# A change to a kernel

A Trainium2 kernel in raw Bass. Each change is traced through the code before it is run; then its result is given, and at the end why.

## The inputs

From the reference program:

~~~python
kernel_name = 'mk_macaron_d1_jaxref_r8_5b4eb3'
~~~

The reference program's inputs, by name, type and shape:

~~~text
L0_attn_u: float32 [8, 512, 128]
L0_attn_W_in: float32 [296, 128]
L0_attn_conv_w: float32 [160, 1, 4]
L0_attn_conv_b: float32 [160]
L0_attn_dt_bias: float32 [8]
L0_attn_A_log: float32 [8]
L0_attn_Dskip: float32 [8]
L0_attn_ln_w: float32 [256]
L0_attn_ln_b: float32 [256]
L0_attn_W_out: float32 [128, 256]
L0_ffn_router_w: float32 [128, 8]
L0_ffn_router_b: float32 [8]
L0_ffn_routed_w1: float32 [8, 128, 64]
L0_ffn_routed_w3: float32 [8, 128, 64]
L0_ffn_routed_w2: float32 [8, 64, 128]
L0_ffn_shared_w1: float32 [2, 128, 64]
L0_ffn_shared_w3: float32 [2, 128, 64]
L0_ffn_shared_w2: float32 [2, 64, 128]
~~~

## The kernel

This version passes the check below. Parts that the changes do not touch are left out, as marked.

~~~python
import concourse.bass as bass
from concourse import mybir
from contextlib import ExitStack
F32 = mybir.dt.float32
F32R = mybir.dt.float32r
BF16 = mybir.dt.bfloat16
ALU = mybir.AluOpType
ACT = mybir.ActivationFunctionType
AX = mybir.AxisListType
P = 128
B, L, D = 8, 512, 128
SEQ_TILES = L // P
TILES = B * SEQ_TILES
E, H, SHARED, TOP = 8, 64, 2, 2
PAIRS = (E + SHARED) // 2
EPS = 1e-5
HEADS, HDIM, STATE, TAPS = 8, 16, 16, 4
CHUNK = 32
BLOCKS = P // CHUNK
CHUNKS = L // CHUNK
HALF = HEADS * HDIM
HGROUPS = HEADS // BLOCKS
# ... lines 23 to 25 left out
        self.engine, self.sem, self.base, self.most, self.n = engine, sem, base, most, 0
# ... lines 27 to 49 left out
class Norm:
    def __init__(self, nc, R, ctx, tag):
        def sb(name, shape):
            return [ctx.enter_context(nc.sbuf_tensor(f"{tag}_{name}{p}", shape, F32)) for p in range(2)]
        self.X, self.mhalf, self.settled = R["X"], R["mhalf"], R["settled"]
# ... lines 55 to 57 left out
        self.own, self.ve_ready, self.rstd_ready, self.xn_ready = (
            ctx.enter_context(nc.semaphore(f"{tag}_{n}")) for n in ("norm_own", "ve_ready", "rstd_ready", "xn_ready"))
    def x(self, s, t):
        return self.X[:, bass.ds(s * SEQ_TILES + t, 1), :]
    def stats(self, dve, s):
        for t in range(SEQ_TILES):
            i = dve.bn_stats(self.stats_of[:, t, :], self.x(s, t))
        i.then_inc(self.own, 1)
    def moments(self, dve, s, p, tiles=range(SEQ_TILES)):
        for t in tiles:
            if t == 0:
                dve.wait_ge(self.own, s * 2 + 1)
                settle(dve, self.settled)
            i = dve.bn_aggr(self.mv[p][:, t, :], self.stats_of[:, t, :])
            if t == SEQ_TILES - 1:
                i.then_inc(self.own, 1)
    def variance(self, dve, s, p):
        dve.wait_ge(self.own, s * 2 + 2)
        dve.tensor_scalar(self.ve[p][:, :], self.mv[p][:, :, 1], EPS, None, ALU.add).then_inc(self.ve_ready, 1)
    def power(self, pool, s, p):
        pool.wait_ge(self.ve_ready, s + 1)
        pool.tensor_tensor(self.rstd[p][:, :], self.ve[p][:, :], self.mhalf, ALU.pow).then_inc(self.rstd_ready, 1)
# ... lines 80 to 87 left out
    def first_moments(self, dve):
        for s in range(2):
            self.stats(dve, s)
            self.moments(dve, s, s)
            self.variance(dve, s, s)
    def first_apply(self, dve):
        for s in range(2):
            self.apply(dve, s, s)
def ffn_phase(nc, tag, R, ins, norm, next_norm, load_x, store_x, weights=None):
    X, ident = R["X"], R["ident"]
    with ExitStack() as ctx:
        def sb(name, shape, dt=F32):
            return ctx.enter_context(nc.sbuf_tensor(f"{tag}_{name}", shape, dt))
        def sem(name):
            return ctx.enter_context(nc.semaphore(f"{tag}_{name}"))
        xn, xn_ready = norm.xn, norm.xn_ready
        xh = [sb(f"xh{p}", [P, L], F32R) for p in range(2)]
        xl = [sb(f"xl{p}", [P, L], F32R) for p in range(2)]
        biased, eq = sb("biased", [P, SEQ_TILES, E]), sb("eq", [P, SEQ_TILES, E])
        key = sb("key", [P, SEQ_TILES, E])
# ... lines 108 to 129 left out
        bc_ready, h_ready, hh_ready, hl_ready = sem("bc_ready"), sem("h_ready"), sem("hh_ready"), sem("hl_ready")
# ... lines 131 to 138 left out
        def hidden_written(engine, s, c):
            if c == 0:
                engine.wait_ge(prod_ready, chunk(s, 0) + 1 + CREDIT[prod_ready])
            else:
                engine.wait_ge(h_ready, s * ROUTED + c)
        loading = Loading(nc, R, ins, ctx) if load_x else None
        block = ctx.enter_context(nc.Block())
        @block.sync
        def _(sp):
            if load_x:
                loading.sync(sp)
                weights.sync(sp)
            if store_x:
                for s in range(B):
                    sp.wait_ge(x_done, s + 1 + CREDIT[x_done])
                    sp.dma_start(R["out_dram"][s], X[:, s * SEQ_TILES:(s + 1) * SEQ_TILES, :])\
                        .then_inc(stored, 16)
                sp.wait_ge(stored, 16 * B)
        @block.gpsimd
        def _(pool):
# ... lines 159 to 161 left out
            def low_part(s, c):
                pool.wait_ge(hh_ready, chunk(s, c) + 1)
                pool.tensor_tensor(hl[c][:, :], h[c][:, :], hh[c][:, :], ALU.subtract).then_inc(hl_ready, 1)
            pool.sem_inc(hl_ready, CREDIT[hl_ready])
            if load_x:
                pool.wait_ge(loading.core_in, 16)
                norm.power(pool, 0, 0)
                norm.power(pool, 1, 1)
                loading.pool_router(pool)
                loading.pool_up(pool)
            softmax_power(0)
            if load_x:
                loading.pool_down(pool)
            def step(s, p, first, last):
                if not first:
                    low_part(s - 1, 4)
                low_part(s, 0)
# ... lines 179 to 193 stand in the diff
                act.wait_ge(xT_ready, s + 1)
                act.activation(xh[p][:, :], PT[:, :], ACT.Copy).then_inc(xh_ready, 1)
            def gates_out(s, p):
                act.wait_ge(gTp_ready, s + 1)
                act.activation(gT[p][:, :], PB[0:GROWS, :], ACT.Copy).then_inc(gT_ready, 1)
# ... lines 199 to 203 left out
            def high_part(s, c):
                hidden_written(act, s, c)
                act.wait_ge(down_done, chunk(s, c) + 1 - PAIRS + CREDIT[down_done])
                act.activation(hh[c][:, :], h[c][:, :], ACT.Copy).then_inc(hh_ready, 1)
            def out_copy(s):
                act.wait_ge(down_done, chunk(s, PAIRS) + CREDIT[down_done])
                act.wait_ge(back_ready, s + CREDIT[back_ready])
                act.activation(oT[:, :], PD[:, :], ACT.Copy).then_inc(oT_ready, 1)
            act.sem_inc(oT_ready, CREDIT[oT_ready])
            if load_x:
                loading.scalar_loads(act)
                loading.scalar_router(act)
            x_high(0, 0)
            if load_x:
# ... lines 218 to 228 stand in the diff
                high_part(s, 1)
                if not first:
# ... lines 231 to 239 left out
        def _(dve):
# ... lines 241 to 244 left out
            class Gates:
# ... lines 246 to 275 left out
                def weights(self):
# ... lines 277 to 292 left out
            def product(s, p, c):
                n, b = chunk(s, c), buf(p, c)
                dve.wait_ge(sil_ready, n + 1)
                if c == 0:
                    dve.wait_ge(hl_ready, n + 1 - PAIRS + CREDIT[hl_ready])
                out = h[0] if c == 0 else pr[b]
                dve.tensor_tensor(out[:, :], sil[b][:, :], PU[b][:, :], ALU.mult).then_inc(prod_ready, 1)
            def gated(s, p, c):
                n, b = chunk(s, c), buf(p, c)
                dve.wait_ge(prod_ready, n + 1 + CREDIT[prod_ready])
                dve.wait_ge(bc_ready, s * ROUTED + c)
                dve.wait_ge(hl_ready, n + 1 - PAIRS + CREDIT[hl_ready])
                dve.tensor_tensor(h[c][:, :], pr[b][:, :], PB[:, :], ALU.mult).then_inc(h_ready, 1)
            def residual(s):
                dve.wait_ge(back_ready, s + 1 + CREDIT[back_ready])
                seq = X[:, bass.ds(s * SEQ_TILES, SEQ_TILES), :]
                dve.tensor_tensor(seq, seq, PT[:, :].rearrange("p (t d) -> p t d", d=D), ALU.add).then_inc(x_done, 1)
            for one_sem in (prod_ready, x_done):
                dve.sem_inc(one_sem, CREDIT[one_sem])
            if load_x:
                dve.memset(X[:, TILES:, :], 0.0)
                weights.clear(dve)
                for s in range(2):
                    dve.wait_ge(loading.x_loaded[s], 16)
                    norm.stats(dve, s)
                    if s:
                        norm.apply(dve, 0, 0)
                    norm.moments(dve, s, s)
                    norm.variance(dve, s, s)
            x_low(0, 0)
            if load_x:
                dve.wait_ge(loading.core_in, 16)
                dve.wait_ge(loading.router_in, 32)
            g = Gates(0, 0)
            g.logits()
            g.largest(0)
            if load_x:
                norm.apply(dve, 1, 1, [0])
            g.equal(0)
            if load_x:
                norm.apply(dve, 1, 1, [1])
            g.order()
            if load_x:
                norm.apply(dve, 1, 1, [2])
            g.first_of()
            if load_x:
                norm.apply(dve, 1, 1, [3])
            g.mark(0)
            g.remove()
            g.largest(1)
# ... lines 343 to 347 left out
            g.denominator()
            g.weights()
            g.parts()
            g.place()
            if load_x:
                for s in range(2, B):
# ... lines 354 to 368 stand in the diff
                product(s, p, 0)
                norm.stats(dve, s + 2)
# ... lines 371 to 400 left out
                g.weights()
                gated(s, p, 4)
# ... lines 403 to 410 stand in the diff
            def four(out, src, done):
# ... lines 412 to 426 left out
            def gates_turn(s, p):
                pe.wait_ge(spots_ready, s + 1)
                four(lambda cols: PB[0:GROWS, cols], lambda t: spots[p][:, t, :], gTp_ready)
# ... lines 430 to 443 left out
            def down(s, c):
# ... lines 445 to 448 left out
                split_mm(pe, PD[:, :], R["wd_hi"][:, cols], R["wd_lo"][:, cols], hh[c][:, :], hl[c][:, :],
                         c == 0, c == PAIRS - 1).then_inc(down_done, 1)
            def back(s):
                pe.wait_ge(oT_ready, s + 1 + CREDIT[oT_ready])
                four(lambda cols: PT[:, cols], lambda t: oT[:, t * P:(t + 1) * P], back_ready)
            for one_sem in (down_done, back_ready):
                pe.sem_inc(one_sem, CREDIT[one_sem])
            if load_x:
                pe.wait_ge(loading.core_in, 16)
            pe.wait_ge(xn_ready, 1)
            four(lambda cols: PT[:, cols], lambda t: xn[0][:, t, :], xT_ready)
            if load_x:
                pe.wait_ge(loading.router_split, 1)
            router(0, 0)
            if load_x:
# ... lines 464 to 470 stand in the diff
                elif not last:
                    x_turn(s + 1, 1 - p)
# ... lines 473 to 478 stand in the diff
                gates_spread(s, p, 1)
                if not first:
# ... lines 481 to 530 left out
def allocate(nc, R, ins, ctx):
    def sb(name, shape, dt=F32):
        return ctx.enter_context(nc.sbuf_tensor(name, shape, dt))
    NU = PAIRS * P
    R["settled"] = ctx.enter_context(nc.semaphore("settled"))
    R["X"] = sb("X", [P, TILES + SEQ_TILES, D])
    R["const"] = sb("const", [P, ins["constants"].shape[1]])
    for name, (at, n) in CONSTANTS.items():
        R[name] = R["const"][:, at:at + n]
# ... lines 540 to 543 left out
        R[name] = sb(name, shape, dt)
    R["bank"] = [ctx.enter_context(nc.psum_tensor(f"bank{k}", [P, 512], F32)) for k in range(8)]
class Loading:
    def __init__(self, nc, R, ins, ctx):
        NU = PAIRS * P
        self.R, self.ins = R, ins
        self.wg, self.wu, self.wd, self.wd_half = (
            ctx.enter_context(nc.sbuf_tensor(f"{n}_in", [P, NU], F32)) for n in ("wg", "wu", "wd", "wd_half"))
        (self.core_in, self.const_in, self.router_in, self.wg_in, self.wu_in, self.wd_in, self.hi_ready, self.halved,
         self.router_split, self.up_split, self.down_split, self.gates_spreader) = (
            ctx.enter_context(nc.semaphore(n)) for n in (
                "core_in", "const_in", "router_in", "wg_in", "wu_in", "wd_in", "hi_ready", "halved", "router_split",
                "up_split", "down_split", "gates_spreader"))
        self.x_loaded = [ctx.enter_context(nc.semaphore(f"x_loaded{s}")) for s in range(B)]
        self.x_dram = ins["L0_attn_u"].rearrange("b (t p) d -> b p t d", p=P)
    def load_x(self, sp, s):
        sp.dma_start(self.R["X"][:, s * SEQ_TILES:(s + 1) * SEQ_TILES, :], self.x_dram[s]).then_inc(self.x_loaded[s], 16)
    def sync(self, sp):
        self.load_x(sp, 0)
        self.load_x(sp, 1)
        for w, which, loaded in ((self.wg, "w1", self.wg_in), (self.wu, "w3", self.wu_in)):
            v = w[:, :].rearrange("p (e h) -> p e h", h=H)
            sp.dma_start(v[:, 0:SHARED, :], self.ins[f"L0_ffn_shared_{which}"].rearrange("e d h -> d e h")).then_inc(loaded, 16)
            sp.dma_start(v[:, SHARED:, :], self.ins[f"L0_ffn_routed_{which}"].rearrange("e d h -> d e h")).then_inc(loaded, 16)
        for s in range(2, B):
            self.load_x(sp, s)
    def scalar_loads(self, act):
        R, ins = self.R, self.ins
# ... lines 572 to 582 left out
        R = self.R
# ... lines 584 to 606 left out
class MambaWeights:
    def __init__(self, nc, R, ins, ctx):
# ... lines 609 to 611 left out
        def tmp(name, shape, dt=F32):
            return ctx.enter_context(nc.sbuf_tensor(name, shape, dt))
        def sems(names):
            return [ctx.enter_context(nc.semaphore(n)) for n in names.split()]
        self.R, self.ins = R, ins
# ... lines 617 to 626 left out
        sb("cb_x", [P, 1])
        sb("cb_bc", [P, 1])
        self.rz, self.rx, self.rbc, self.rdt = tmp("rz", [P, D]), tmp("rx", [P, D]), tmp("rbc", [P, D]), tmp("rdt", [HEADS, D])
        self.cw_x, self.cw_bc = tmp("cw_x", [P, TAPS]), tmp("cw_bc", [P, TAPS])
        self.tx, self.tbc = tmp("tx", [P, TAPS, D]), tmp("tbc", [P, TAPS, D])
        self.wo_rows, self.wo_raw, self.wo, self.wo_z = (
            tmp("wo_rows", [P, 2 * D]), tmp("wo_raw", [P, 2 * D]), tmp("wo", [P, 2 * D]), tmp("wo_z", [P, D]))
        self.share, self.lnb_cols = tmp("share", [P, P]), tmp("lnb_cols", [P, 2, P])
        self.lnw, self.lnb = tmp("lnw", [P, 2]), tmp("lnb", [P, 2])
        self.alog, self.dskip, self.dcol, self.dcol8 = (
# ... lines 637 to 647 stand in the diff
        dve.memset(self.R["cb_bc"][:, :], 0.0).then_inc(self.cleared, 1)
        dve.memset(self.share[:, :], 1.0 / (2 * HALF))
    def sync(self, sp):
        R, ins = self.R, self.ins
# ... lines 652 to 657 left out
        loads = [(self.wo_rows[:, :], ins["L0_attn_W_out"]), (self.rz[:, :], W_in[0:HALF, :]),
# ... lines 659 to 666 left out
        small = [(self.alog[:, :], row(ins["L0_attn_A_log"])), (self.dskip[:, :], row(ins["L0_attn_Dskip"])),
# ... lines 668 to 671 left out
        self.loads = 16 * len(loads), 16 * len(small)
        sp.wait_ge(self.cleared, 3)
        for dst, src in loads:
# ... lines 675 to 691 stand in the diff
        act.activation(self.alog[:, :], self.alog[:, :], ACT.Exp).then_inc(self.rate_exp, 1)
        act.wait_ge(self.dt_turned, 1)
        act.activation(self.R["wdt_parts"][:, 0:HEADS], self.dt_bank[:, 0:HEADS], ACT.Copy).then_inc(self.dt_high, 1)
    def scalar_conv(self, act):
        act.wait_ge(self.x_turned, 1)
        act.activation(self.R["wx_hi"][:, :], self.x_bank[:, :], ACT.Copy).then_inc(self.x_high, 1)
        act.wait_ge(self.bc_turned, 1)
# ... lines 699 to 705 stand in the diff
        dve.wait_ge(self.dt_high, 1)
        dve.tensor_tensor(self.R["wdt_parts"][:, HEADS:2 * HEADS], self.dt_bank[:, 0:HEADS],
                          self.R["wdt_parts"][:, 0:HEADS], ALU.subtract).then_inc(self.dt_split, 1)
    def vector_out(self, dve):
        dve.wait_ge(self.wo_turned, 1)
        dve.tensor_copy(self.wo_raw[:, :], self.wo_bank[:, 0:2 * D]).then_inc(self.raw_ready, 1)
        dve.wait_ge(self.raw_ready, 1)
# ... lines 713 to 715 left out
        i.then_inc(self.wo_ready, 1)
    def vector_conv(self, dve):
# ... lines 718 to 724 stand in the diff
        dve.tensor_tensor(self.R["wo_y"][:, :], self.wo[:, 0:D], self.mean_bank[:, 0:D], ALU.subtract)
# ... lines 726 to 732 stand in the diff
        pe.transpose(self.dt_bank[:, 0:HEADS], self.rdt[:, :], ident[0:HEADS, 0:HEADS]).then_inc(self.dt_turned, 1)
# ... lines 734 to 736 left out
        for t in range(TAPS):
            i = pe.transpose(self.x_bank[:, t * P:(t + 1) * P], self.tx[:, t, :], ident)
        i.then_inc(self.x_turned, 1)
# ... lines 740 to 747 stand in the diff
        for j in range(2):
            i = pe.matmul(self.mean_bank[:, D:2 * D], self.lnb_cols[:, j, :], self.wo_raw[:, j * D:(j + 1) * D],
                          start=(j == 0), stop=(j == 1))
# ... lines 751 to 757 stand in the diff
        def sb(name, shape, dt=F32):
            return ctx.enter_context(nc.sbuf_tensor(f"m_{name}", shape, dt))
        def sems(names):
            return [ctx.enter_context(nc.semaphore(f"m_{n}")) for n in names.split()]
        TH = SEQ_TILES * HEADS
        NC = BLOCKS * STATE
        PAD = TAPS - 1
        xn, xn_ready = norm.xn, norm.xn_ready
        xh = [sb(f"xh{p}", [P, PAD + L], F32R) for p in range(2)]
        xl = [sb(f"xl{p}", [P, PAD + L], F32R) for p in range(2)]
# ... lines 768 to 773 left out
        carry = sb("carry", [P, STATE, CHUNKS])
        xc, Cc, Bc = sb("xc", [P, L]), sb("Cc", [NC, L]), sb("Bc", [STATE, L])
        xdt, xdec = sb("xdt", [P, L]), sb("xdec", [P, L])
        XB = sb("XB", [P, SEQ_TILES, BLOCKS, HGROUPS, BLOCKS * HDIM])
# ... lines 778 to 781 left out
        after_chunk, state = sb("after_chunk", [P, STATE, CHUNKS]), sb("state", [P, CHUNKS, STATE])
# ... lines 783 to 789 left out
        PXT, PX, PBT, PST = bk[3], bk[3], bk[3], bk[3]
        PSTT, PYO, PBC, PGR = bk[4], bk[4], bk[4], bk[4]
# ... lines 792 to 800 left out
        (xh_ready, exp_ready, decay_ready, carry_ready, xc_ready, cb_ready, e0_ready, e1_ready, states_copied,
         xb_act, yT_ready) = act_sems = sems(
            "xh_ready exp_ready decay_ready carry_ready xc_ready cb_ready e0_ready e1_ready states_copied xb_act yT_ready")
        (xl_ready, neg_ready, at_ready, ab_ready, totx_ready, xdt_ready, xdec_ready, xb_dve,
         bm_ready, gm_ready, m0_ready, m1_ready, scan_done, yo_ready, yz_ready, ve2_ready, zstats_done,
         x_done) = dve_sems = sems(
            "xl_ready neg_ready at_ready ab_ready totx_ready xdt_ready xdec_ready xb_dve "
# ... lines 808 to 814 stand in the diff
                engine.sem_inc(one, 1)
        def now(engine, *which):
            s, which = which[-1], which[:-1]
            for one in which:
                engine.wait_ge(one, s + 2)
        def before(engine, *which):
            s, which = which[-1], which[:-1]
            for one in which:
                engine.wait_ge(one, s + 1)
# ... lines 824 to 827 left out
        def spread_block(engine, c, b):
            src = xdt[c * CHUNK:(c + 1) * CHUNK, :].rearrange("p (t g b k) -> p t g b k", t=SEQ_TILES, g=HGROUPS,
                                                              b=BLOCKS)[:, :, :, b, :]
            return XB[b * CHUNK:(b + 1) * CHUNK, :, c, :, b * HDIM:(b + 1) * HDIM], src
        block = ctx.enter_context(nc.Block())
# ... lines 833 to 838 stand in the diff
            def spread_decays(s):
# ... lines 840 to 877 left out
        def _(act):
# ... lines 879 to 888 left out
            def carries(s):
                before(act, scan_done, s)
                act.activation(carry[:, :, 1:], PS[:, 257:256 + CHUNKS].rearrange("p (o c) -> p o c", o=1)
                               .to_broadcast([P, STATE, CHUNKS - 1]), ACT.Exp).then_inc(carry_ready, 1)
            def states_copy(s):
                now(act, stt_ready, s)
                before(act, yoff_ready, s)
                act.activation(STs[:, :], PSTT[0:NC, :], ACT.Copy).then_inc(states_copied, 1)
            def y_copy(s):
# ... lines 898 to 907 stand in the diff
                carries(s)
                if not first:
# ... lines 910 to 912 left out
                for g, (seg, m, done) in enumerate(((seg0_ready, m0_ready, e0_ready), (seg1_ready, m1_ready, e1_ready))):
                    now(act, seg, s)
                    before(act, m, s)
# ... lines 916 to 931 stand in the diff
                        dst, src = spread_block(act, c, b)
                        i = act.activation(dst, src, ACT.Copy)
                i.then_inc(xb_act, 1)
            run_steps(act, step)
            states_copy(B - 1)
            y_copy(B - 1)
# ... lines 938 to 949 stand in the diff
                return a[:, :].rearrange("p (h o) -> p h o", o=HDIM)
            def x_low(s, p):
                now(dve, xh_ready, s)
                dve.tensor_tensor(xl[p][:, PAD:], PXT[:, :], xh[p][:, PAD:], ALU.subtract).then_inc(xl_ready, 1)
# ... lines 954 to 1040 left out
            def residual(s):
                now(dve, o_ready, s)
                now(dve, rstd2_ready, s)
                now(dve, bias_added, s)
                for t in range(SEQ_TILES):
                    seq = X[:, bass.ds(s * SEQ_TILES + t, 1), :].rearrange("p o d -> p (o d)")
                    at_col = (t % 2) * 2 * D + HALF
# ... lines 1048 to 1053 stand in the diff
            weights.vector_centre(dve)
            g = TimeSteps(0, 0)
# ... lines 1056 to 1071 left out
            def step(s, p, first, last):
                back = not first
                ahead = not last
# ... lines 1075 to 1130 left out
                dve.tensor_tensor(Bm[:, :, :, :],
# ... lines 1132 to 1134 left out
                                  .to_broadcast([P, SEQ_TILES, BLOCKS, STATE]), ALU.mult).then_inc(bm_ready, 1)
                now(dve, g_ready, s)
                before(dve, g_spread, s)
                dve.tensor_tensor(Gm[:, :, :], tiles(PG, P),
# ... lines 1139 to 1144 stand in the diff
                        i = dve.tensor_copy(dst, src)
# ... lines 1146 to 1151 left out
                dve.tensor_tensor_scan(after_chunk[:, :, :].rearrange("p n c -> p (n c)"),
                                       carry[:, :, :].rearrange("p n c -> p (n c)"), PST[:, 0:STATE * CHUNKS],
                                       0.0, ALU.mult, ALU.add).then_inc(scan_done, 1)
                decayed(s, 1, e1_ready, m1_ready)
# ... lines 1156 to 1172 stand in the diff
            starts(pe, pe_sems)
            def four(out, src, ident, done):
                for t in range(SEQ_TILES):
                    i = pe.transpose(out(t), src(t), ident)
# ... lines 1177 to 1184 stand in the diff
                before(pe, carry_ready, s)
# ... lines 1186 to 1203 left out
            def conv(out, w, p, done):
                for k in range(TAPS):
                    i = split_mm(pe, out, R[f"{w}_hi"][:, tile(k)], R[f"{w}_lo"][:, tile(k)], xh[p][:, k:k + L],
                                 xl[p][:, k:k + L], k == 0, k == TAPS - 1)
                i.then_inc(done, 1)
# ... lines 1209 to 1233 left out
                four(lambda t: PYT[:, tile(t)], lambda t: y[:, tile(t)], R["ident"], yt_ready)
# ... lines 1235 to 1241 left out
            def z_and_output(s, p):
                before(pe, x_done, s)
                for t in range(SEQ_TILES):
                    tt = slice(PAD + t * P, PAD + (t + 1) * P)
                    out = PZ[t // 2][:, (t % 2) * 2 * D:(t % 2 + 1) * 2 * D]
                    pe.matmul(out, xh[p][:, tt], R["wz_hi"][:, :], start=(t % 2 == 0), stop=False, skip_group_check=True)
# ... lines 1248 to 1259 stand in the diff
                if not first:
# ... lines 1261 to 1263 left out
                if first:
                    pe.wait_ge(weights.weights_ready, 1)
                segments(s)
                if not first:
# ... lines 1268 to 1279 stand in the diff
                now(pe, e0_ready, s)
                four(lambda t: PXCT[:, tile(t)], lambda t: xc[:, tile(t)], R["ident"], xt_ready)
# ... lines 1282 to 1318 left out
                i.then_inc(y_ready, 1)
# ... lines 1320 to 1322 left out
            y_turn(B - 1)
            output(B - 1)
def program(nc, ins, out):
    with ExitStack() as ctx:
        R = {}
        out_dram = out.rearrange("b (t p) d -> b p t d", p=P)
        R["out_dram"] = [out_dram[s] for s in range(B)]
        allocate(nc, R, ins, ctx)
        norms = [Norm(nc, R, ctx, tag) for tag in ("ffn1", "mamba", "ffn2")]
        with ExitStack() as mamba_ctx:
            weights = MambaWeights(nc, R, ins, mamba_ctx)
            ffn_phase(nc, "ffn1", R, ins, norms[0], norms[1], True, False, weights)
            mamba_phase(nc, R, norms[1], norms[2], weights)
        ffn_phase(nc, "ffn2", R, ins, norms[2], None, False, True)
def kernel(**inputs):
    import numpy as np
    import concourse.bacc as bacc
    from concourse.bass_utils import run_bass_kernel_spmd
# ... lines 1341 to 1343 left out
    ins = {name: nc.dram_tensor(name, a.shape, mybir.dt.from_np(a.dtype), kind="ExternalInput").ap()
# ... lines 1345 to 1348 left out
~~~

## The check

Each version is built for the chip and then run in the instruction-level simulator with its race detector on. The run must end, and the outputs must be finite and agree with the reference within bounds. A version can fail by a data race, a semaphore race, a deadlock, NaN or inf, wrong values, a read of memory that it has not written, or a refusal by the build. The simulator fills memory that was never written with NaN and refuses most reads of bytes that still belong to an earlier tile. The race detector takes semaphore waits and drains, with what follows from them, as order. Queue order serves between TensorE's matmuls and transposes, except in the row-tile case below; on another engine it does not order a compute instruction's write after an earlier compute instruction's read, whatever the distance. It also counts as data races, when nothing orders them, two engines on one PSUM bank and 32-partition quadrant, reads included; two matmuls from different row tiles of one tiling mode into one bank and quadrant; and two Pool instructions in which different Q7 cores both read or both write the same 16 partitions, the cores being counted from each operand's start partition. A wait on an engine's compute instruction covers its earlier compute instructions. Most reads of SBUF or PSUM bytes last written under another tensor's name are refused, padding included.

## Change 1, to the kernel above

~~~diff
--- before.py
+++ after.py
@@ -179,15 +179,18 @@
                 if not last:
                     norm.power(pool, s + 2, p)
                 low_part(s, 1)
+                if last and next_norm:
+                    next_norm.power(pool, 0, 0)
                 low_part(s, 2)
                 if not last:
                     softmax_power(s + 1)
+                if last and next_norm:
+                    next_norm.power(pool, 1, 1)
                 low_part(s, 3)
+                if last and weights:
+                    weights.taps(pool)
             run_steps(pool, step)
             low_part(B - 1, 4)
-            if next_norm:
-                for s in range(2):
-                    next_norm.power(pool, s, s)
         @block.scalar
         def _(act):
             def x_high(s, p):
@@ -218,11 +221,14 @@
                 loading.scalar_weights(act)
             def step(s, p, first, last):
                 silu(s, p, 0)
-                gates_out(s, p)
+                if not first:
+                    gates_out(s, p)
                 if not last:
                     x_high(s + 1, 1 - p)
                 if not first:
                     high_part(s - 1, 4)
+                if first:
+                    gates_out(s, p)
                 silu(s, p, 1)
                 high_part(s, 0)
                 silu(s, p, 2)
@@ -354,15 +360,29 @@
                     dve.wait_ge(loading.x_loaded[s], 16)
             def step(s, p, first, last):
                 if last:
+                    ahead = next_norm is not None
                     product(s, p, 0)
-                    if next_norm:
-                        next_norm.first_moments(dve)
-                    for c in range(1, PAIRS):
-                        product(s, p, c)
-                        gated(s, p, c)
-                        if c == 3:
-                            residual(s - 1)
-                    if next_norm:
+                    if ahead:
+                        next_norm.stats(dve, 0)
+                    product(s, p, 1)
+                    if ahead:
+                        next_norm.moments(dve, 0, 0)
+                    gated(s, p, 1)
+                    if ahead:
+                        next_norm.variance(dve, 0, 0)
+                        next_norm.stats(dve, 1)
+                    product(s, p, 2)
+                    if ahead:
+                        next_norm.moments(dve, 1, 1)
+                    gated(s, p, 2)
+                    if ahead:
+                        next_norm.variance(dve, 1, 1)
+                    product(s, p, 3)
+                    residual(s - 1)
+                    gated(s, p, 3)
+                    product(s, p, 4)
+                    gated(s, p, 4)
+                    if ahead:
                         next_norm.first_apply(dve)
                     return
                 g = Gates(s + 1, 1 - p)
@@ -403,8 +423,6 @@
                 g.parts()
                 g.place()
             run_steps(dve, step)
-            if weights:
-                weights.taps(dve)
             residual(B - 1)
         @block.tensor
         def _(pe):
@@ -464,7 +482,8 @@
                 pe.wait_ge(loading.up_split, 2)
             def step(s, p, first, last):
                 up(s, p, 0)
-                gates_turn(s, p)
+                if not first:
+                    gates_turn(s, p)
                 if first:
                     pe.wait_ge(xn_ready, 2)
                     four(lambda cols: PT[:, cols], lambda t: xn[1][:, t, :], xT_ready)
@@ -473,6 +492,8 @@
                 if not first:
                     down(s - 1, 2)
                 up(s, p, 1)
+                if first:
+                    gates_turn(s, p)
                 if first and load_x:
                     pe.wait_ge(loading.gates_spreader, 1)
                     pe.wait_ge(loading.down_split, 1)
@@ -637,11 +658,11 @@
             tmp("alog", [P, HEADS]), tmp("dskip", [P, HEADS]), tmp("dcol", [P, 1]), tmp("dcol8", [P, HEADS]))
         (self.cleared, self.rows_in, self.small, self.own_skip, self.dt_turned, self.dt_high, self.dt_split, self.x_turned,
          self.bc_turned, self.wo_turned, self.x_high, self.bc_high, self.z_high, self.raw_ready, self.wo_ready,
-         self.mean_ready, self.wo_z_ready, self.z_turned, self.rate_exp, self.weights_ready, self.rate_ready) = sems(
+         self.mean_ready, self.wo_z_ready, self.z_turned, self.rate_exp, self.weights_ready, self.rate_ready, self.conv_split, self.taps_ready) = sems(
             "cleared rows_in small own_skip dt_turned dt_high dt_split x_turned bc_turned wo_turned x_high bc_high z_high "
-            "raw_ready wo_ready mean_ready wo_z_ready z_turned rate_exp weights_ready rate_ready")
+            "raw_ready wo_ready mean_ready wo_z_ready z_turned rate_exp weights_ready rate_ready conv_split taps_ready")
         bk = R["bank"]
-        self.x_bank, self.bc_bank, self.wo_bank, self.z_bank, self.mean_bank, self.dt_bank = bk[0], bk[2], bk[5], bk[4], bk[6], bk[7]
+        self.x_bank, self.bc_bank, self.wo_bank, self.z_bank, self.mean_bank, self.dt_bank = bk[0], bk[2], bk[5], bk[7], bk[6], bk[7]
     def clear(self, dve):
         dve.memset(self.rbc[:, :], 0.0).then_inc(self.cleared, 1)
         dve.memset(self.cw_bc[:, :], 0.0).then_inc(self.cleared, 1)
@@ -675,17 +696,19 @@
             sp.dma_start(dst, src).then_inc(self.rows_in, 16)
         for dst, src in small:
             sp.dma_start(dst, src).then_inc(self.small, 16)
-    def taps(self, dve):
+    def taps(self, engine):
+        engine.wait_ge(self.rows_in, self.loads[0])
+        for t in range(TAPS):
+            engine.tensor_scalar(self.tx[:, t, :], self.rx[:, :], self.cw_x[:, t:t + 1], None, ALU.mult)
+            i = engine.tensor_scalar(self.tbc[:, t, :], self.rbc[:, :], self.cw_bc[:, t:t + 1], None, ALU.mult)
+        i.then_inc(self.taps_ready, 1)
+    def vector_skip(self, dve):
         R = self.R
-        dve.wait_ge(self.rows_in, self.loads[0])
         dve.wait_ge(self.small, self.loads[1])
         dve.tensor_tensor(self.dcol8[:, :], self.dskip[:, :], R["head_of"], ALU.mult).then_inc(self.own_skip, 1)
-        for t in range(TAPS):
-            dve.tensor_scalar(self.tx[:, t, :], self.rx[:, :], self.cw_x[:, t:t + 1], None, ALU.mult)
-            dve.tensor_scalar(self.tbc[:, t, :], self.rbc[:, :], self.cw_bc[:, t:t + 1], None, ALU.mult)
+        dve.tensor_copy(self.lnb_cols[:, :, :], self.lnb[:, :].rearrange("p (j o) -> p j o", o=1).to_broadcast([P, 2, P]))
         dve.wait_ge(self.own_skip, 1)
         dve.tensor_reduce(self.dcol[:, :], self.dcol8[:, :], AX.X, ALU.add).then_inc(self.own_skip, 1)
-        dve.tensor_copy(self.lnb_cols[:, :, :], self.lnb[:, :].rearrange("p (j o) -> p j o", o=1).to_broadcast([P, 2, P]))
         dve.wait_ge(self.own_skip, 2)
         dve.tensor_scalar(R["skip"][:, :], R["ident"], self.dcol[:, 0:1], None, ALU.mult)
     def scalar_rate(self, act):
@@ -699,7 +722,7 @@
         act.activation(self.R["wbc_hi"][:, :], self.bc_bank[:, :], ACT.Copy).then_inc(self.bc_high, 1)
     def scalar_z(self, act):
         act.wait_ge(self.z_turned, 1)
-        act.activation(self.R["wz_hi"][:, :], self.z_bank[:, 0:P + D], ACT.Copy).then_inc(self.z_high, 1)
+        act.activation(self.R["wz_hi"][:, :], self.z_bank[:, 2 * D:4 * D], ACT.Copy).then_inc(self.z_high, 1)
     def vector_rate(self, dve):
         dve.wait_ge(self.rate_exp, 1)
         dve.tensor_scalar(self.R["decay_rate"][:, :], self.alog[:, :], -1.0, None, ALU.mult).then_inc(self.rate_ready, 1)
@@ -718,7 +741,8 @@
         dve.wait_ge(self.x_high, 1)
         dve.tensor_tensor(self.R["wx_lo"][:, :], self.x_bank[:, :], self.R["wx_hi"][:, :], ALU.subtract)
         dve.wait_ge(self.bc_high, 1)
-        dve.tensor_tensor(self.R["wbc_lo"][:, :], self.bc_bank[:, :], self.R["wbc_hi"][:, :], ALU.subtract)
+        dve.tensor_tensor(self.R["wbc_lo"][:, :], self.bc_bank[:, :], self.R["wbc_hi"][:, :], ALU.subtract)\
+            .then_inc(self.conv_split, 1)
     def vector_centre(self, dve):
         dve.wait_ge(self.mean_ready, 1)
         dve.tensor_tensor(self.wo_z[:, :], self.wo[:, D:2 * D], self.mean_bank[:, 0:D], ALU.subtract).then_inc(self.wo_z_ready, 1)
@@ -726,7 +750,7 @@
         dve.tensor_copy(self.R["out_bias"][:, :], self.mean_bank[:, D:2 * D])
     def vector_z(self, dve):
         dve.wait_ge(self.z_high, 1)
-        dve.tensor_tensor(self.R["wz_lo"][:, :], self.z_bank[:, 0:P + D], self.R["wz_hi"][:, :], ALU.subtract)\
+        dve.tensor_tensor(self.R["wz_lo"][:, :], self.z_bank[:, 2 * D:4 * D], self.R["wz_hi"][:, :], ALU.subtract)\
             .then_inc(self.weights_ready, 1)
     def turn(self, pe):
         ident = self.R["ident"]
@@ -740,8 +764,9 @@
         for t in range(TAPS):
             i = pe.transpose(self.bc_bank[:, t * P:(t + 1) * P], self.tbc[:, t, :], ident)
         i.then_inc(self.bc_turned, 1)
-        pe.transpose(self.z_bank[:, 0:P], self.rz[:, :], ident)
     def centre(self, pe):
+        pe.wait_ge(self.dt_split, 1)
+        pe.transpose(self.z_bank[:, 2 * D:3 * D], self.rz[:, :], self.R["ident"])
         pe.wait_ge(self.wo_ready, 1)
         for j in range(2):
             pe.matmul(self.mean_bank[:, 0:D], self.share[:, :], self.wo[:, j * D:(j + 1) * D], start=(j == 0), stop=(j == 1))
@@ -751,7 +776,7 @@
         i.then_inc(self.mean_ready, 1)
     def z_to_output(self, pe):
         pe.wait_ge(self.wo_z_ready, 1)
-        pe.matmul(self.z_bank[:, P:P + D], self.rz[:, :], self.wo_z[:, :], start=True, stop=True).then_inc(self.z_turned, 1)
+        pe.matmul(self.z_bank[:, 3 * D:4 * D], self.rz[:, :], self.wo_z[:, :], start=True, stop=True).then_inc(self.z_turned, 1)
 def mamba_phase(nc, R, norm, next_norm, weights):
     X, bk = R["X"], R["bank"]
     with ExitStack() as ctx:
@@ -808,7 +833,7 @@
             "bm_ready gm_ready m0_ready m1_ready scan_done yo_ready yz_ready ve2_ready zstats_done x_done")
         (r0_ready, r1_ready, cm_ready, rstd2_ready, bias_added, state_ready) = pool_sems = sems(
             "r0_ready r1_ready cm_ready rstd2_ready bias_added state_ready")
-        own_time, own_out, own_decay = sems("own_time own_out own_decay")
+        own_time, own_out, own_decay, pads_cleared, xb_cleared = sems("own_time own_out own_decay pads_cleared xb_cleared")
         TIME_OPS, OUT_OPS = 15, 2
         def starts(engine, made):
             for one in made:
@@ -833,6 +858,12 @@
         @block.gpsimd
         def _(pool):
             starts(pool, pool_sems)
+            for p in range(2):
+                pool.memset(xh[p][:, 0:PAD].bitcast(F32), 0.0)
+                pool.memset(xl[p][:, 0:PAD].bitcast(F32), 0.0)
+            pool.memset(carry[:, :, 0:1], 0.0)
+            pool.memset(state[:, 0:1, :], 0.0).then_inc(pads_cleared, 1)
+            pool.memset(XB[:, :, :, :, :], 0.0).then_inc(xb_cleared, 1)
             def out_power(s):
                 now(pool, ve2_ready, s)
                 pool.tensor_tensor(rstd2[:, :], ve2[:, :], R["mhalf"], ALU.pow).then_inc(rstd2_ready, 1)
@@ -898,10 +929,22 @@
                 now(act, yt_ready, s)
                 before(act, o_ready, s)
                 act.activation(yT[:, :], PYT[:, :], ACT.Copy).then_inc(yT_ready, 1)
+            def x_out(s):
+                now(act, x_ready, s)
+                before(act, y_ready, s)
+                act.activation(xc[:, :], PX[:, :], ACT.Silu, bias=R["cb_x"][:, 0:1]).then_inc(xc_ready, 1)
+            def bc_out(s):
+                now(act, bc_ready, s)
+                before(act, cm_ready, s)
+                act.activation(Cc[:, :], PBC[0:NC, :], ACT.Silu, bias=R["cb_bc"][0:NC, 0:1])
+                act.activation(Bc[:, :], PBC[NC:NC + STATE, :], ACT.Silu, bias=R["cb_bc"][NC:NC + STATE, 0:1])\
+                    .then_inc(cb_ready, 1)
             weights.scalar_rate(act)
             x_high(0, 0)
             weights.scalar_conv(act)
             dt_exp(0)
+            x_out(0)
+            bc_out(0)
             weights.scalar_z(act)
             def step(s, p, first, last):
                 decays(s, p)
@@ -916,16 +959,12 @@
                     act.activation(Eg[g][:, :], PSEG[g][:, :], ACT.Exp).then_inc(done, 1)
                 if not last:
                     dt_exp(s + 1)
-                now(act, x_ready, s)
-                before(act, y_ready, s)
-                act.activation(xc[:, :], PX[:, :], ACT.Silu, bias=R["cb_x"][:, 0:1]).then_inc(xc_ready, 1)
-                if not first:
+                if not first:
+                    x_out(s)
                     y_copy(s - 1)
-                now(act, bc_ready, s)
-                before(act, cm_ready, s)
-                act.activation(Cc[:, :], PBC[0:NC, :], ACT.Silu, bias=R["cb_bc"][0:NC, 0:1])
-                act.activation(Bc[:, :], PBC[NC:NC + STATE, :], ACT.Silu, bias=R["cb_bc"][NC:NC + STATE, 0:1])\
-                    .then_inc(cb_ready, 1)
+                    bc_out(s)
+                else:
+                    act.wait_ge(xb_cleared, 1)
                 now(act, xdt_ready, s)
                 for c in range(BLOCKS // 2, BLOCKS):
                     for b in range(BLOCKS):
@@ -938,12 +977,6 @@
         @block.vector
         def _(dve):
             starts(dve, dve_sems)
-            dve.memset(XB[:, :, :, :, :], 0.0)
-            dve.memset(state[:, 0:1, :], 0.0)
-            dve.memset(carry[:, :, 0:1], 0.0)
-            for p in range(2):
-                dve.memset(xh[p][:, 0:PAD].bitcast(F32), 0.0)
-                dve.memset(xl[p][:, 0:PAD].bitcast(F32), 0.0)
             def heads(a, at):
                 return a[:, at:at + TH].rearrange("p (h o) -> p h o", o=1).to_broadcast([P, TH, HDIM])
             def per_head(a):
@@ -1048,6 +1081,7 @@
                     i = dve.scalar_tensor_tensor(seq, PZ[t // 2][:, at_col:at_col + D], rstd2[:, t:t + 1], seq,
                                                  ALU.mult, ALU.add)
                 i.then_inc(x_done, 1)
+            weights.vector_skip(dve)
             weights.vector_rate(dve)
             weights.vector_out(dve)
             x_low(0, 0)
@@ -1139,6 +1173,8 @@
                                   R["causal_block"].rearrange("p (o l) -> p o l", o=1).to_broadcast([P, SEQ_TILES, P]),
                                   ALU.mult).then_inc(gm_ready, 1)
                 before(dve, y_ready, s)
+                if first:
+                    dve.wait_ge(xb_cleared, 1)
                 for c in range(BLOCKS // 2):
                     for b in range(BLOCKS):
                         dst, src = spread_block(dve, c, b)
@@ -1156,17 +1192,21 @@
                 z_stats(s)
                 if ahead:
                     norm.apply(dve, s + 2, p)
-                else:
-                    next_norm.first_moments(dve)
             run_steps(dve, step)
-            next_norm.first_apply(dve)
+            next_norm.stats(dve, 0)
+            next_norm.moments(dve, 0, 0)
+            next_norm.variance(dve, 0, 0)
             states_part(B - 1, 1)
+            next_norm.stats(dve, 1)
             y_sum(B - 1)
+            next_norm.moments(dve, 1, 1)
+            next_norm.variance(dve, 1, 1)
             for t in range(SEQ_TILES):
                 y_stats(B - 1, t)
             for t in range(SEQ_TILES):
                 y_moments(B - 1, t)
             y_variance(B - 1)
+            next_norm.first_apply(dve)
             residual(B - 1)
         @block.tensor
         def _(pe):
@@ -1177,8 +1217,10 @@
                 i.then_inc(done, 1)
             def x_turn(s, p):
                 pe.wait_ge(xn_ready, s + 1)
-                if not isinstance(s, int) or s > 0:
+                if not isinstance(s, int) or s > 1:
                     before(pe, scan_done, s - 1)
+                elif s == 1:
+                    now(pe, xc_ready, 0)
                 four(lambda t: PXT[:, tile(t)], lambda t: xn[p][:, t, :], R["ident"], xT_ready)
             def times(s, p):
                 now(pe, xl_ready, s)
@@ -1248,12 +1290,16 @@
                     pe.matmul(out, xh[p][:, tt], R["wz_lo"][:, :], start=False, stop=False, skip_group_check=True)
                     i = pe.matmul(out, xl[p][:, tt], R["wz_hi"][:, :], start=False, stop=True, skip_group_check=True)
                 i.then_inc(z_ready, 1)
+            pe.wait_ge(weights.taps_ready, 1)
             weights.turn(pe)
             x_turn(0, 0)
             weights.centre(pe)
-            pe.wait_ge(weights.dt_split, 1)
             times(0, 0)
+            pe.wait_ge(weights.conv_split, 1)
+            pe.wait_ge(pads_cleared, 1)
+            conv(PX[:, :], "wx", 0, x_ready)
             weights.z_to_output(pe)
+            conv(PBC[:, :], "wbc", 0, bc_ready)
             sums(0)
             totals(0)
             def step(s, p, first, last):
@@ -1268,12 +1314,12 @@
                     states_out(s - 1)
                 if not last:
                     times(s + 1, 1 - p)
-                conv(PX[:, :], "wx", p, x_ready)
-                if not first:
+                if not first:
+                    conv(PX[:, :], "wx", p, x_ready)
                     now(pe, e1_ready, s)
                     y_turn(s - 1)
-                before(pe, yo_ready, s)
-                conv(PBC[:, :], "wbc", p, bc_ready)
+                    before(pe, yo_ready, s)
+                    conv(PBC[:, :], "wbc", p, bc_ready)
                 if not first:
                     output(s - 1)
                 now(pe, xc_ready, s)
~~~

### Trace

1. Hunks in order.
 - FFN Pool: `next_norm.power` moves into the last step; `weights.taps(pool)` is added.
 - FFN Act and PE: in the first step `gates_out` and `gates_turn` come later (PB, gT, `gTp_ready`).
 - FFN Vector: the next norm's statistics are interleaved in the last step; `taps(dve)` goes.
 - MambaWeights: `conv_split` and `taps_ready` are new; `z_bank` goes from bk[4] to bk[7], columns 256:512; `taps` is split, with `vector_skip` the new half; the rz transpose moves to `centre`.
 - Mamba: memsets of pads, `carry`, `state` and XB move to Pool with `pads_cleared` and `xb_cleared`; sequence 0's convolutions and `x_out`/`bc_out` move to the prologue; the tail norm work is spread; `x_turn` gets a new wait.

2. Pool powers in the last FFN step, s = 7. Pool runs `low_part(7, 1)`, then waits `ve_ready >= 1`. Does Vector get there without Pool? Vector runs product 0, stats 0, product 1, moments 0, gated 1, variance 0. Gated 1 waits for hl of the previous step's chunk 1, already issued by Pool. Power 1 waits for `ve_ready >= 2`, given after gated 2, which needs hl of step 6 only. `residual(6)` needs `low_part(6, 4)`, the first Pool work of this step. No cycle.

3. Norm counters there. stats 0 gives own = 1, moments 0 waits 1 and gives 2, variance 0 waits 2, stats 1 gives 3, moments 1 waits 3 and gives 4, variance 1 waits 4. `stats_of` is one buffer: can stats 1 overwrite it while moments 0 reads? Vector queue order would not cover that. `dve.wait_ge(self.own, s * 2 + 2)` in variance 0 stands between, after the increment on moments 0's last instruction. Closed. X of sequences 0 and 1 had its residual in steps 1 and 2.

4. `taps(pool)`. It waits `rows_in` for all loads. SP issues them after `cleared >= 3`, so rbc and cw_bc zeros come first. tx and tbc have F32 SBUF operands starting at partition 0 with a [P,1] scalar, no PSUM, so the same Q7 cores own the same partitions throughout. PE reads tx after `pe.wait_ge(weights.taps_ready, 1)`, set on the last Pool instruction, which covers the earlier ones. `low_part(7, 4)` is only delayed; SP waits on nothing from Pool here. `weights` is None in ffn2.

5. First-step gates. PE now runs up 0, x turn of 1, up 1, `gates_turn`; Act runs silu 0, `x_high(1)`, `gates_out`, silu 1. Act's `gTp_ready` wait needs PE past up 1. Up 1 of sequence 0 could only want a free PU buffer, and no earlier chunk has used one except chunk 0 at most. `gates_spread(s, p, 1)` follows `gates_turn`. The body of `up` is left out; nothing printed forms a cycle.

6. `vector_skip`. It waits `small`, writes dcol8 (own_skip 1), lnb_cols, dcol after wait 1, skip after wait 2. PE reads lnb_cols in `centre` after `wo_ready`, raised by `vector_out`, which Vector issues after `vector_skip`. That wait covers the copy.

7. z in bk[7]. dt is read there by Act (`dt_high`) and Vector (`dt_split`). PE does `pe.wait_ge(self.dt_split, 1)` before the rz transpose; Vector waited `dt_high` before that subtraction, so both readers are covered. The transpose fills 256:384 and the start=True matmul 384:512. The Trainium skill's PSUM page says such a start clears bits over the bank, not data, so the transposed half survives. Act reads 256:512 after `z_turned`, Vector after `z_high`. Widths are 2·128 = 256, equal to the old P + D.

8. Does another product share bk[7] at that time? `times(0, 0)` now runs between the transpose and `z_to_output`, and `sums(0)` and `totals(0)` follow. Their bank is in lines 783 to 789, left out. If that bank were bk[7], a race would be possible; the printed lines do not decide it.

9. Early conv in bk[3]. PX shares the bank with PXT. PE has passed `times(0, 0)`, whose `now(pe, xl_ready, s)` covers x_low, which itself waited for xh. So both PXT readers are done. wx_lo and wbc_lo come with `conv_split`, wx_hi and wbc_hi through Vector's waits on `x_high` and `bc_high`. Pads come with `pads_cleared`. Then x_turn(1) writes bk[3] again: the old wait on scan_done would pass at once, but `now(pe, xc_ready, 0)` waits for 2, that is credit 1 plus x_out(0). For x_turn(2) in step 1 `before(scan_done, 1)` waits 2, scan 0 done. Closed.

10. PBC in bk[4]. With z gone from bk[4], the first writer is conv wbc. Readers are the two Silus, ending in `cb_ready`. The first later bk[4] product, PGR, takes its operand from Gm, which comes from PG, the product of Cc and Bc, and so must follow `cb_ready`; its lines are left out. Credits: `before(act, cm_ready, 0)` and `before(act, y_ready, 0)` want 1, given by `starts`.

11. Could the prologue deadlock? PE waits `wo_ready`, `conv_split`, `wo_z_ready`. Act order is x_high(0), scalar_conv, dt_exp(0), x_out, bc_out, scalar_z. `vector_centre` needs only `mean_ready`, given before `conv_split` is wanted. vector_conv and vector_z stand in lines 1056 to 1071, left out. If vector_z came first, Vector would wait z_high, Act z_turned, PE conv_split: a cycle. If vector_conv is first, as the methods are written, none. Not shown.

12. Pool memsets. XB is zeroed before spreading: Act has `act.wait_ge(xb_cleared, 1)`, Vector the same before its `spread_block` loop. `carry` column 0 is read by the scan, after Vector's xb_cleared wait, which covers the earlier Pool memset. `state` row 0 reaches PE behind `pads_cleared`. The memset regions in xh and xl are 0:3, disjoint from PAD onward. Per-engine `xb_cleared` counts are met once each in step 0, where `first` is true.

13. Mamba tail. variance 0 separates moments 0 from stats 1, as in step 3. Vector now does `y_sum(B - 1)` before variance 1. Does Pool need `ve_ready >= 2` before something y_sum needs, such as `state_ready` for sequence 7? Pool's body at 840 to 877 is left out; with the power calls placed after Pool's state work there is no cycle. `first_apply` waits for both powers ahead of `residual(B - 1)`, and out_power(7) needs only y_variance, issued before it.

14. Weighing. No printed line gives a fault. The riskiest new access is the conv into bk[3] and x_turn(1) over it, closed by `now(pe, xc_ready, 0)`; next is z in bk[7], closed against dt by `pe.wait_ge(self.dt_split, 1)`. Unclosed remain the bank of `times` (a race) and two hidden orders (a deadlock). The forecast is a pass, with deadlock or race the alternatives.

Verdict before the run: it passes the check (chance of passing: 64 in 100).

### Result

The version failed with a data race.

~~~text
RaceCondition: Single-core race (core 0)
READ(alog) without proper synchronization with prior op WRITE(alog) that updates small to 16, but this READ only waited on small >= 0. The prior op is SDMA packets on HWDGE queue of SP (qSPDynamicHW) engines 0,1,2,3,4,5,6,7,8,9,10,11,12,13,14,15 (#33 on engine 0).
Prior Instruction I-86 :  SP DMACopy out=[dt.float32@alog_set:[[8, 128], [1, 8]]] in=[dt.float32@L0_attn_A_log_set:[[0, 128], [1, 8]]] queue=qSPDynamicHW mode=Copy oob_is_err=True cce_op=AluOpType.bypass single_packet=False ant_dge_precooked=True  update:S[small]+=16
Current Instruction I-1720 : ACT Activation out=[dt.float32@alog_set:[[8, 128], [1, 8]]] in=[dt.float32@alog_set:[[8, 128], [1, 8]], 0, 1, 0] func=ActivationFunctionType.Exp  update:S[rate_exp]++1
~~~

## Trying a fix

I-86 is the SP load of `alog`, whose completion adds 16 to `small`. I-1720 is the Exp in `scalar_rate`, which reads `alog` with nothing waited on `small`: the message gives `small >= 0`. Before the change, Vector waited for `self.loads[1]` on `small` inside `taps`, in the ffn1 block, so the end of that block very likely carried the order to every engine. The change kept only the `rows_in` wait in `taps` and moved the `small` wait into `vector_skip`, in the mamba block, which orders Vector but not Act's Exp. A repair must supply the full count before any engine uses the small loads. A wait in `scalar_rate` would stand on Act only, while the list of small loads is partly left out; a wait in `taps` serves all engines, as before.

~~~diff
--- before.py
+++ after.py
@@ -699,4 +699,5 @@
     def taps(self, engine):
         engine.wait_ge(self.rows_in, self.loads[0])
+        engine.wait_ge(self.small, self.loads[1])
         for t in range(TAPS):
             engine.tensor_scalar(self.tx[:, t, :], self.rx[:, :], self.cw_x[:, t:t + 1], None, ALU.mult)
~~~

Pool now waits for all small loads at the end of its last ffn1 step, so the block's end puts them before Act's Exp, as Vector's old wait did. SP issues those loads after `cleared >= 3`, which needs nothing from this point of Pool, so no cycle arises, and no count changes. The remaining risk is a second fault hidden behind this one: the bank of `times`, or the left-out order around `vector_conv` and `vector_z`. A pass is likelier. Chance of passing: 80 in 100.

The patched version stopped with an error in the simulator.

~~~text
RuntimeError: Attempt to wait on semaphore #177 ffn2_x_done but uncleared and last updated by x_loaded7
~~~

### A second try, on top of the first

The first fault is gone: `alog` is no longer named, and the run now reaches a wait in ffn2. A second fault that it hid shows. `ffn2_x_done` has hardware semaphore 177, whose last update came under the name `x_loaded7`, an ffn1 load of 16, and it was not cleared between. SP waits on `x_done` first thing in ffn2. The change adds four semaphores, `conv_split` and `taps_ready` in `MambaWeights`, `pads_cleared` and `xb_cleared` in `mamba_phase`. They likely shifted the numbering, so that ffn2 takes a number left dirty by ffn1; the allocator is not printed. The repair must return both scopes to their former counts. `cleared`, already 3, can count taps, pads and XB as 4, 5 and 6; `raw_ready` can count the conv split as 2.

~~~diff
--- before.py
+++ after.py
@@ -659,7 +659,7 @@
         (self.cleared, self.rows_in, self.small, self.own_skip, self.dt_turned, self.dt_high, self.dt_split, self.x_turned,
          self.bc_turned, self.wo_turned, self.x_high, self.bc_high, self.z_high, self.raw_ready, self.wo_ready,
-         self.mean_ready, self.wo_z_ready, self.z_turned, self.rate_exp, self.weights_ready, self.rate_ready, self.conv_split, self.taps_ready) = sems(
+         self.mean_ready, self.wo_z_ready, self.z_turned, self.rate_exp, self.weights_ready, self.rate_ready) = sems(
             "cleared rows_in small own_skip dt_turned dt_high dt_split x_turned bc_turned wo_turned x_high bc_high z_high "
-            "raw_ready wo_ready mean_ready wo_z_ready z_turned rate_exp weights_ready rate_ready conv_split taps_ready")
+            "raw_ready wo_ready mean_ready wo_z_ready z_turned rate_exp weights_ready rate_ready")
         bk = R["bank"]
         self.x_bank, self.bc_bank, self.wo_bank, self.z_bank, self.mean_bank, self.dt_bank = bk[0], bk[2], bk[5], bk[7], bk[6], bk[7]
@@ -703,5 +703,5 @@
             engine.tensor_scalar(self.tx[:, t, :], self.rx[:, :], self.cw_x[:, t:t + 1], None, ALU.mult)
             i = engine.tensor_scalar(self.tbc[:, t, :], self.rbc[:, :], self.cw_bc[:, t:t + 1], None, ALU.mult)
-        i.then_inc(self.taps_ready, 1)
+        i.then_inc(self.cleared, 1)
     def vector_skip(self, dve):
         R = self.R
@@ -744,5 +744,5 @@
         dve.wait_ge(self.bc_high, 1)
         dve.tensor_tensor(self.R["wbc_lo"][:, :], self.bc_bank[:, :], self.R["wbc_hi"][:, :], ALU.subtract)\
-            .then_inc(self.conv_split, 1)
+            .then_inc(self.raw_ready, 1)
     def vector_centre(self, dve):
         dve.wait_ge(self.mean_ready, 1)
@@ -835,5 +835,5 @@
         (r0_ready, r1_ready, cm_ready, rstd2_ready, bias_added, state_ready) = pool_sems = sems(
             "r0_ready r1_ready cm_ready rstd2_ready bias_added state_ready")
-        own_time, own_out, own_decay, pads_cleared, xb_cleared = sems("own_time own_out own_decay pads_cleared xb_cleared")
+        own_time, own_out, own_decay = sems("own_time own_out own_decay")
         TIME_OPS, OUT_OPS = 15, 2
         def starts(engine, made):
@@ -864,6 +864,6 @@
                 pool.memset(xl[p][:, 0:PAD].bitcast(F32), 0.0)
             pool.memset(carry[:, :, 0:1], 0.0)
-            pool.memset(state[:, 0:1, :], 0.0).then_inc(pads_cleared, 1)
-            pool.memset(XB[:, :, :, :, :], 0.0).then_inc(xb_cleared, 1)
+            pool.memset(state[:, 0:1, :], 0.0).then_inc(weights.cleared, 1)
+            pool.memset(XB[:, :, :, :, :], 0.0).then_inc(weights.cleared, 1)
             def out_power(s):
                 now(pool, ve2_ready, s)
@@ -966,5 +966,5 @@
                     bc_out(s)
                 else:
-                    act.wait_ge(xb_cleared, 1)
+                    act.wait_ge(weights.cleared, 6)
                 now(act, xdt_ready, s)
                 for c in range(BLOCKS // 2, BLOCKS):
@@ -1176,5 +1176,5 @@
                 before(dve, y_ready, s)
                 if first:
-                    dve.wait_ge(xb_cleared, 1)
+                    dve.wait_ge(weights.cleared, 6)
                 for c in range(BLOCKS // 2):
                     for b in range(BLOCKS):
@@ -1292,11 +1292,11 @@
                     i = pe.matmul(out, xl[p][:, tt], R["wz_hi"][:, :], start=False, stop=True, skip_group_check=True)
                 i.then_inc(z_ready, 1)
-            pe.wait_ge(weights.taps_ready, 1)
+            pe.wait_ge(weights.cleared, 4)
             weights.turn(pe)
             x_turn(0, 0)
             weights.centre(pe)
             times(0, 0)
-            pe.wait_ge(weights.conv_split, 1)
-            pe.wait_ge(pads_cleared, 1)
+            pe.wait_ge(weights.raw_ready, 2)
+            pe.wait_ge(weights.cleared, 5)
             conv(PX[:, :], "wx", 0, x_ready)
             weights.z_to_output(pe)
~~~

Both scopes hold as many semaphores as in the passing kernel, so the numbering should match it. SP's wait for 3 on `cleared` precedes Pool's increment to 4, which follows the loads; 5 and 6 come from Pool in its own order. Vector waits for 1 on `raw_ready` before raising it to 2. The new risk is a semaphore race on a shared count. The larger doubt is that the allocator explanation rests on unprinted code. Chance of passing: 74 in 100.

The patched version passed the check.

The run confirms the patch as a whole: both messages are gone (not run on a chip). It cures the `alog` read through Pool's wait, at the price of Pool waiting for `small` in ffn1. Sharing counters keeps all four signals. Semaphore numbering, the block's end as an order for all engines, and the place of `vector_conv` remain guesses at left-out lines. Neither the merged counters nor the wait on 4 was tested alone. The second try's "must return both scopes to their former counts" says more than the runs show: a clear of the semaphore was not tried, and the two scopes were not tested apart. No line of the patch clears a semaphore, so ffn2 still depends on which numbers it takes.

## Why change 1 failed

The deciding rule is on the Trainium skill's DMA page: only the full increment shows that a DMA's data has landed, and DMAs of one queue are not ordered in completion. Before the change, Vector's wait for the full count in the first FFN phase, very likely carried on by that block's end, protected Act's read.

The second fault has another rule. A wait for at least a count means something only if the semaphore starts from the value that the code assumes. A count left by an earlier owner of the same hardware semaphore can satisfy the wait too soon. That returning to the former number of semaphores cleared the message fits a shift in numbering; the allocator is not printed.

A chip has the first hazard too. The load is issued a whole phase earlier, so stale values would be a matter of timing; not run.

The trace in hindsight. Step 6 stopped short. It followed `vector_skip` ("It waits `small`") through Vector's own uses and to PE, and never asked who else had relied on the removed `dve.wait_ge(self.small, self.loads[1])`. The wait was assumed to serve only the engine that issues it.

The printed code showed otherwise. `small = [(self.alog[:, :], ...` ties `alog` to that semaphore, and `scalar_rate` begins by reading it with no wait.

Step 4 checked Pool's wait on `rows_in` and PE's on `taps_ready`, but not who had lost the wait on `small`. Its "for all loads" holds only for the list `loads`; the small loads count on `small`. Step 11 listed Act's order in the prologue beginning at `x_high(0)` and so left out `scalar_rate`, the very call that fails. Step 14's "No printed line gives a fault" is therefore false.

Step 1 listed `conv_split`, `taps_ready`, `pads_cleared` and `xb_cleared`, but no step asked what four more semaphores do to the numbers that ffn2 takes. The printed lines could raise that question, not settle it.

Steps 8 and 11 raised a possible bank race and a possible cycle without settling them. The patched version leaves the banks and the order of those calls alone and passes, so the check found neither.

To carry over. When a wait on a DMA semaphore moves to a later phase, list every buffer that the semaphore's loads fill and every engine that reads them. Check that each reader still has that wait, or one that follows from it, before its first access. When a change adds semaphores, ask also whether a later phase may take a number that still holds an earlier count.
